# A change to a kernel

A Trainium2 kernel in raw Bass. Each change is traced through the code before it is run; then its result is given, and at the end why.

## The inputs

The reference program's inputs, by name, type and shape:

~~~text
x: float32 [4, 512, 512]
ctx_512: float32 [4, 512, 128]
mask_SxS2_bk1: bool [512, 512]
mask_BxS2_bf0: bool [4, 512]
g_xattn: float32 [1]
g_ffn: float32 [1]
L0_xattn_Wq: float32 [128, 128]
L0_xattn_bq: float32 [128]
L0_xattn_Wk: float32 [128, 128]
L0_xattn_bk: float32 [128]
L0_ffn_Wg: float32 [8, 512]
L0_ffn_W1: float32 [8, 256, 512]
L0_ffn_W2: float32 [8, 512, 256]
L0_ffn_W3: float32 [8, 256, 512]
L0_ffn_bias: float32 [8]
~~~

## The kernel

This version passes the check below. Parts that the changes do not touch are left out, as marked.

~~~python
from contextlib import ExitStack
import concourse.bass as bass
from concourse import mybir
F32 = mybir.dt.float32
F32R = mybir.dt.float32r
BF16 = mybir.dt.bfloat16
U8 = mybir.dt.uint8
ALU = mybir.AluOpType
ACT = mybir.ActivationFunctionType
AX_X = mybir.AxisListType.X
ds = bass.ds
P = 128
EPS = 1e-5
TOP_K = 2
MASKED = -1e30
LOWEST = -1e29
def flamingo_gated_block(nc, x, ctx_t, wqk_t, bqk, gains_bias, attn_mask, key_mask, wg_t, experts, out):
    B, S, D = x.shape
    E = experts.shape[0]
    KC = D // P
    NT = S // P
    PIECES = experts.shape[2]
    FC = PIECES // 3
    PARTS = 3
# ... lines 25 to 27 left out
    SCALING = float(P) ** -0.5
    assert (B, S, D, E, FC) == (4, 512, 512, 8, 2)
    with ExitStack() as ctx:
# ... lines 31 to 34 left out
        def sem(name):
            return ctx.enter_context(nc.semaphore(name))
        acc = sb("acc", [P, B * NT * D])
        xt_hi = sb("xt_hi", [P, B * GRP], F32R)
        xt_lo = sb("xt_lo", [P, B * GRP], F32R)
        w_hi = sb("w_hi", [P, 2, PIECES, D], F32R)
        w_lo = sb("w_lo", [P, 2, PIECES, D], F32R)
        w_raw = sb("w_raw", [P, PIECES, D])
        g_hi = sb("g_hi", [P, 2, FC, S], F32R)
        g_lo = sb("g_lo", [P, 2, FC, S], F32R)
        th = sb("th", [P, FC, S])
        gate = sb("gate", [P, FC, S])
        ctx_sb = sb("ctx_sb", [P, S])
        wqk_sb = sb("wqk_sb", [P, 2 * P])
        bqk_sb = sb("bqk_sb", [P, 2])
        q_sb = sb("q_sb", [P, S])
        k_sb = sb("k_sb", [P, S])
        attn_neg = sb("attn_neg", [P, NT, S], BF16)
        key_u8 = sb("key_u8", [P, B * S], U8)
        key_neg = sb("key_neg", [P, S], BF16)
        neg = sb("neg", [P, 2, S], BF16)
        prob = sb("prob", [P, 2, S])
        xn = sb("xn", [P, D])
        xt_f32 = sb("xt_f32", [P, KC, P])
        ident = sb("ident", [P, P])
        attn_u8 = gate[:, 0, :].bitcast(U8).rearrange("p (t s) -> p t s", t=NT)
        bn1 = sb("bn1", [P, NT, 6])
        mv1 = sb("mv1", [P, NT, 2])
        ve1 = sb("ve1", [P, NT])
        rstd1 = sb("rstd1", [P, NT])
        rs1 = sb("rs1", [P, NT])
        zmax = sb("zmax", [P, NT])
        nbias = sb("nbias", [P, NT])
        psum_row = sb("psum_row", [P, NT])
        rden = sb("rden", [P, NT])
        rgain = sb("rgain", [P, NT])
# ... lines 71 to 76 left out
        minus_half = sb("minus_half", [P, NT])
        gb_sb = sb("gb_sb", [P, 2 + E])
        tg = sb("tg", [P, 2])
        half_gain = sb("half_gain", [P, 1])
        wg_sb = sb("wg_sb", [P, KC, E])
        lg = sb("lg", [P, NT, E])
        lt = sb("lt", [P, NT, E])
        sig = sb("sig", [P, NT, E])
        sc = sb("sc", [P, NT, E])
        before = sb("before", [P, E, E], BF16)
        above = sb("above", [P, NT, E, E], BF16)
        ties = sb("ties", [P, NT, E, E], BF16)
        rank = sb("rank", [P, NT, E])
        picked = sb("picked", [P, NT, E])
        wsum = sb("wsum", [P, NT])
        wrec = sb("wrec", [P, NT])
        wts = sb("wts", [P, B * NT * E])
        ps_h = [[psum(f"ps_h{m}_{c}") for c in range(FC)] for m in (1, 3)]
        ps_o = [psum(f"ps_o{i}") for i in range(2)]
        ps_s = psum("ps_s")
        ps_t = psum("ps_t")
# ... lines 98 to 104 stand in the diff
        s_ctx_in = sem("s_ctx_in")
        s_x_in = sem("s_x_in")
        s_w_in = [sem(f"s_w_in{part}") for part in range(PARTS)]
        s_out = sem("s_out")
        s_zero = sem("s_zero")
        s_ident = sem("s_ident")
        s_half = sem("s_half")
        s_attn_neg = sem("s_attn_neg")
        s_neg = sem("s_neg")
        s_rstd1 = sem("s_rstd1")
# ... lines 115 to 117 left out
        s_xlo = sem("s_xlo")
        s_glo = sem("s_glo")
        s_whi = sem("s_whi")
        s_wlo = sem("s_wlo")
        s_proj = sem("s_proj")
# ... lines 123 to 128 stand in the diff
        s_tg = sem("s_tg")
        s_qk = sem("s_qk")
        s_exp = sem("s_exp")
        s_sq = sem("s_sq")
        s_xn = sem("s_xn")
        s_xt32 = sem("s_xt32")
        s_xhi = sem("s_xhi")
# ... lines 136 to 138 left out
        s_bn1 = sem("s_bn1")
        s_mv1 = sem("s_mv1")
        s_ve1 = sem("s_ve1")
        s_rs1 = sem("s_rs1")
# ... lines 143 to 145 left out
        s_rden = sem("s_rden")
        s_rgain = sem("s_rgain")
        s_x1 = sem("s_x1")
        s_nmean = sem("s_nmean")
        s_key_neg = sem("s_key_neg")
        s_lg = sem("s_lg")
# ... lines 152 to 166 stand in the diff
        def _(sp):
            def load_ctx(b):
                sp.dma_start(ctx_sb[:], ctx_t[ds(b, 1)].rearrange("a p n -> p (a n)")).then_inc(s_ctx_in, 16)
            def load_x(b):
                sp.dma_start(acc[:, ds(b * (NT * D), NT * D)].rearrange("p (t n) -> p t n", t=NT),
                             x[ds(b, 1)].rearrange("a (t p) n -> p (a t) n", p=P)).then_inc(s_x_in, 16)
            def load_w(e, part):
                a, z = 2 * part, 2 * part + 2
                sp.dma_start(w_raw[:, a:z, :], experts[ds(e, 1), :, a:z, :].rearrange("a p m n -> p (a m) n")).then_inc(
# ... lines 176 to 183 stand in the diff
                    sp.dma_start(key_u8[:], key_mask.partition_broadcast(P)).then_inc(s_masks_in, 16)
                    sp.dma_start(attn_u8, attn_mask.rearrange("(t p) n -> p t n", p=P)).then_inc(s_masks_in, 16)
            load_w(0, 0)
            load_w(0, 1)
            sp.dma_start(wg_sb[:], wg_t).then_inc(s_wg_in, 16)
            load_w(0, 2)
            load_x(1)
            sp.wait_ge(s_proj, 2)
# ... lines 192 to 209 stand in the diff
                             acc[:, ds(tile * D, D)]).then_inc(s_out, 16)
            with sp.Fori(0, B) as g:
                for t in range(NT):
                    sp.wait_ge(s_acc, (g + B * (E - 1)) * NT + t + 1)
                    store_tile(g * NT + t, t)
            sp.wait_ge(s_out, 16 * B * NT)
        @block.gpsimd
        def _(pool):
            def wait_apart(done, value):
                pool.wait_ge(done, value)
                if not isinstance(value, int):
                    pool.sem_inc(s_apart_pool, 1)
# ... lines 222 to 233 stand in the diff
                wait_apart(s_sq, tile + 1)
                pool.tensor_scalar(ve2[:, col], sqsum2[:, col], 1.0 / D, EPS, ALU.mult, ALU.add).then_inc(s_ve2, 1)
                pool.wait_ge(s_ve2, tile + 1)
                pool.tensor_tensor(rstd2[:, col], ve2[:, col], minus_half[:, col], ALU.pow).then_inc(s_rstd2, 1)
                pool.wait_ge(s_rstd2, tile + 1)
                pool.tensor_tensor(shift2[:, col], rstd2[:, col], nmean2[:, col], ALU.mult).then_inc(s_shift2, 1)
            def split_x_lo(b, t):
                tile = b * NT + t
                pool.wait_ge(s_xhi, tile + 1)
# ... lines 243 to 256 stand in the diff
                a, z = 2 * part, 2 * part + 2
                wait_apart(s_w_in[part], 16 * (e + 1))
                pool.tensor_copy(w_hi[:, slot, a:z, :], w_raw[:, a:z, :]).then_inc(s_whi, 1)
                split_w_lo(e, slot, part)
            pool.memset(ident[:], 0.0).then_inc(s_zero, 1)
            pool.memset(before[:], 1.0).then_inc(s_zero, 1)
            pool.memset(minus_half[:], -0.5).then_inc(s_half, 1)
            pool.wait_ge(s_zero, 2)
            pool.affine_select(out=ident[:], in_=ident[:], compare_op=ALU.not_equal, fill=1.0, base=0,
                               pattern=[[-1, P]], channel_multiplier=1).then_inc(s_ident, 1)
# ... lines 267 to 278 stand in the diff
            rstd_second(0, 1)
            split_x_lo(0, 0)
            rstd_second(0, 2)
# ... lines 282 to 306 stand in the diff
            def pair(b):
                masks(b + 1, 0)
                rstd_first(b + 1)
                masks(b + 1, 1)
                masks(b + 1, 2)
                rstd_second(b + 1, 0)
                split_g_lo(2 * b, 0, 0)
                masks(b + 1, 3)
                rstd_second(b + 1, 1)
                split_g_lo(2 * b, 0, 1)
                split_x_lo(b + 1, 0)
                split_x_lo(b + 1, 1)
                rstd_second(b + 1, 2)
                split_g_lo(2 * b + 1, 1, 0)
                split_x_lo(b + 1, 2)
                rstd_second(b + 1, 3)
                split_g_lo(2 * b + 1, 1, 1)
                split_x_lo(b + 1, 3)
            with pool.Fori(1, B - 1) as b:
# ... lines 326 to 329 left out
            pool.wait_ge(s_h3, FC * (n + 1))
# ... lines 331 to 335 left out
            split_w(2, 0, 2)
            def expert(e, slot, loads_next):
                for g in range(B):
                    n = B * e + g
                    if loads_next and g > 0:
                        if g == 1:
                            wait_apart(s_o, NT * B * e)
                        split_w(e + 1, 1 - slot, g - 1)
                    split_g_lo(n, g % 2, 0)
                    split_g_lo(n, g % 2, 1)
            with pool.Fori(1, E // 2 - 1) as p:
                for slot in range(2):
                    expert(2 * p + slot, slot, True)
            expert(E - 2, 0, True)
            expert(E - 1, 1, False)
        @block.scalar
        def _(act):
            def wait_apart(done, value):
                act.wait_ge(done, value)
                if not isinstance(value, int):
                    act.sem_inc(s_apart_act, 1)
            def project(b, i, bank=ps_s):
                act.wait_ge(s_proj, 2 * b + i + 1)
                act.activation((q_sb, k_sb)[i][:], bank[:], ACT.Identity,
# ... lines 360 to 371 stand in the diff
                if not (isinstance(tile, int) and tile < 1):
                    act.wait_ge(s_xpose, tile)
# ... lines 374 to 389 stand in the diff
            def hidden_tanh(n, c):
                k = n * FC + c
                act.wait_ge(s_h1, k + 1)
                if not (isinstance(k, int) and k < FC):
                    act.wait_ge(s_gate, k - FC + 1)
                act.activation(th[:, c, :], ps_h[0][c][:], ACT.Tanh, scale=0.5).then_inc(s_th, 1)
            def split_g_hi(n, par, c):
                k = n * FC + c
                act.wait_ge(s_prod, k + 1)
                if not (isinstance(n, int) and n < 2):
                    act.wait_ge(s_o, NT * (n - 1))
                act.copy(g_hi[:, par, c, :], gate[:, c, :]).then_inc(s_ghi, 1)
            def split_w_hi(slot, part):
# ... lines 403 to 449 stand in the diff
            normed(1, 2)
            exponentials(1, 3)
            split_g_hi(1, 1, 0)
            hidden_tanh(1, 1)
            squares(1, 3)
            split_g_hi(1, 1, 1)
            transposed(1, 2)
            normed(1, 3)
            transposed(1, 3)
            def pair(b):
# ... lines 460 to 462 left out
                project(b + 1, 1, ps_t)
                hidden_tanh(n, 0)
                exponentials(b + 1, 0)
                split_g_hi(n, 0, 0)
                squares(b + 1, 0)
                exponentials(b + 1, 1)
                normed(b + 1, 0)
                hidden_tanh(n, 1)
                squares(b + 1, 1)
                split_g_hi(n, 0, 1)
# ... lines 473 to 485 left out
                split_g_hi(n + 1, 1, 1)
                transposed(b + 1, 3)
            with act.Fori(1, B - 1) as b:
                pair(b)
            router_tanh(B - 1)
            def hidden(n, par):
                hidden_tanh(n, 0)
                split_g_hi(n, par, 0)
                hidden_tanh(n, 1)
                split_g_hi(n, par, 1)
            with act.Fori(B - 1, B * E // 2) as u:
                hidden(2 * u, 0)
                hidden(2 * u + 1, 1)
        @block.vector
        def _(dve):
            def wait_apart(done, value):
                dve.wait_ge(done, value)
                if not isinstance(value, int):
                    dve.sem_inc(s_apart_dve, 1)
            def key_mask_row(b):
                if isinstance(b, int) and b < 1:
                    dve.wait_ge(s_masks_in, 32)
                else:
                    dve.wait_ge(s_neg, NT * b)
# ... lines 510 to 573 stand in the diff
                    dve.wait_ge(s_lt, b)
                dve.tensor_copy(lg[:, t, :], bank[:, 0:E]).then_inc(s_lg, 1)
            def router(b):
                step = [0]
# ... lines 578 to 581 left out
                full = [P, NT, E, E]
                dve.wait_ge(s_lt, b + 1)
                done(dve.tensor_scalar(sig[:], lt[:], 0.5, 0.5, ALU.mult, ALU.add))
                gate_bias = gb_sb[:, 2:2 + E].unsqueeze(1).to_broadcast([P, NT, E])
                done(dve.tensor_tensor(sc[:], sig[:], gate_bias, ALU.add))
# ... lines 587 to 590 left out
                done(dve.tensor_tensor(ties[:], ties[:], before[:].unsqueeze(1).to_broadcast(full), ALU.mult))
                done(dve.tensor_tensor(above[:], above[:], ties[:], ALU.add))
                done(dve.tensor_reduce(rank[:], above[:], AX_X, ALU.add))
                done(dve.scalar_tensor_tensor(out=picked[:], in0=rank[:], scalar=float(TOP_K), in1=sig[:],
                                              op0=ALU.is_lt, op1=ALU.mult))
                done(dve.tensor_reduce(wsum[:], picked[:], AX_X, ALU.add))
                done(dve.reciprocal(wrec[:], wsum[:]))
                dve.scalar_tensor_tensor(out=wts[:, ds(b * (NT * E), NT * E)].rearrange("p (t e) -> p t e", t=NT),
                                         in0=picked[:], scalar=half_gain[:],
                                         in1=wrec[:].unsqueeze(2).to_broadcast([P, NT, E]),
                                         op0=ALU.mult, op1=ALU.mult).then_inc(s_wts, 1)
            def gated(n, c):
                k = n * FC + c
                dve.wait_ge(s_th, k + 1)
                if not (isinstance(k, int) and k < FC):
                    dve.wait_ge(s_glo, k - FC + 1)
                dve.scalar_tensor_tensor(out=gate[:, c, :], in0=th[:, c, :], scalar=1.0, in1=ps_h[0][c][:],
                                         op0=ALU.add, op1=ALU.mult).then_inc(s_gate, 1)
            def times_h3(n, c):
                k = n * FC + c
                dve.wait_ge(s_h3, k + 1)
                dve.wait_ge(s_gate, k + 1)
                dve.tensor_tensor(gate[:, c, :], gate[:, c, :], ps_h[1][c][:], ALU.mult).then_inc(s_prod, 1)
            def add_output(n, e, g, t):
                dve.wait_ge(s_o, n * NT + t + 1)
                row = acc[:, ds((g * NT + t) * D, D)]
# ... lines 617 to 654 stand in the diff
            gated(1, 0)
            scores(1, 3)
            times_h3(1, 0)
            residual(1, 3)
# ... lines 659 to 669 left out
            def pair(b):
                n = 2 * b
                key_mask_row(b + 1)
                first_stats(b + 1)
                gated(n, 0)
                masked_scores(b + 1, 0)
                first_scale(b + 1)
                bias(b + 1, 0)
# ... lines 678 to 723 left out
            for t in range(NT):
                add_output(LAST, E - 1, B - 1, t)
        @block.tensor
        def _(pe):
            def project(b, i, bank=ps_s):
                pe.wait_ge(s_ctx_in, 16 * (b + 1))
                if i == 0 and not (isinstance(b, int) and b == 0):
                    pe.wait_ge(s_z, NT * b)
                pe.matmul(bank[:], wqk_sb[:, i * P:(i + 1) * P], ctx_sb[:], start=True,
                          stop=True).then_inc(s_proj, 1)
            def scores(b, t, bank=ps_s, skipped=0):
                pe.wait_ge(s_qk, 2 * b + 2)
                if t > 0 and bank is ps_s and not (isinstance(b, int) and b == 0):
                    pe.wait_ge(s_z, b * NT + t - skipped)
                pe.matmul(bank[:], q_sb[:, t * P:(t + 1) * P], k_sb[:], start=True,
                          stop=True).then_inc(s_scores, 1)
            def transpose(b, t, bank=ps_t):
                tile = b * NT + t
                pe.wait_ge(s_xn, tile + 1)
                if not (isinstance(b, int) and b == 0):
                    pe.wait_ge(s_lg, tile)
                for k in range(KC):
                    mm = pe.transpose(bank[:, k * P:(k + 1) * P], xn[:, k * P:(k + 1) * P], ident[:])
                mm.then_inc(s_xpose, 1)
            def logits(b, t, bank=ps_t):
# ... lines 749 to 755 stand in the diff
                kk = n * FC + c
                if not (isinstance(n, int) and n == 0):
                    pe.wait_ge((s_gate, s_prod)[m], kk - FC + 1)
                a, size = (0, S) if half is None else (half * (S // 2), S // 2)
                bank = ps_h[m][c][:, a:a + size]
                for k in range(KC):
                    w = slice(k * P, (k + 1) * P)
                    hi = w_hi[:, slot, 2 * c + m, w]
                    lo = w_lo[:, slot, 2 * c + m, w]
                    x_hi = xt_hi[:, ds(g * GRP + (k * S + a), size)]
                    x_lo = xt_lo[:, ds(g * GRP + (k * S + a), size)]
# ... lines 767 to 774 stand in the diff
                    pe.wait_ge(s_glo, FC * (n + 1))
                if not (isinstance(n, int) and n == 0 and t < 2):
                    pe.wait_ge(s_acc, n * NT + t - 1)
                bank = ps_o[t % 2]
                tok = slice(t * P, (t + 1) * P)
                for c in range(FC):
                    pe.matmul(bank[:], g_hi[:, par, c, tok], w_hi[:, slot, 2 * FC + c, :],
                              start=(c == 0), stop=False)
                    pe.matmul(bank[:], g_hi[:, par, c, tok], w_lo[:, slot, 2 * FC + c, :],
                              start=False, stop=False)
# ... lines 785 to 792 stand in the diff
            scores(0, 1, first_s[1])
# ... lines 794 to 839 stand in the diff
            logits(1, 2)
            output(0, 0, 0, 2)
# ... lines 842 to 848 stand in the diff
                pe.wait_ge(s_xlo, NT * (b + 1))
                project(b + 1, 0)
                pe.wait_ge(s_lg, NT * (b + 1))
                project(b + 1, 1, ps_t)
                hidden(n, 0, b, 0, 0)
                scores(b + 1, 0)
                hidden(n, 0, b, 0, 1)
                scores(b + 1, 1)
                hidden(n, 0, b, 1, 0)
                hidden(n, 0, b, 1, 1)
# ... lines 859 to 861 left out
                scores(b + 1, 2)
# ... lines 863 to 867 left out
                hidden(n + 1, 1, b, 0, 0)
                scores(b + 1, 3)
                hidden(n + 1, 1, b, 0, 1)
                transpose(b + 1, 2)
                hidden(n + 1, 1, b, 1, 0)
                logits(b + 1, 2)
                hidden(n + 1, 1, b, 1, 1)
# ... lines 875 to 880 left out
            with pe.Fori(1, B - 1) as b:
                pair(b)
            pe.wait_ge(s_xhi, NT * B)
            pe.wait_ge(s_xlo, NT * B)
            def unit(n, slot, g, prev_n, prev_par, prev_slot):
                for c in range(FC):
                    hidden(n, slot, g, c, 0)
                    hidden(n, slot, g, c, 1)
                for t in range(NT):
                    output(prev_n, prev_par, prev_slot, t)
            unit(2 * B - 2, 0, B - 1, 2 * B - 3, 1, 1)
            unit(2 * B - 1, 1, B - 1, 2 * B - 2, 0, 0)
# ... lines 893 to 901 stand in the diff
            for t in range(NT):
                output(LAST, 1, 1, t)
def kernel(x, ctx_512, mask_SxS2_bk1, mask_BxS2_bf0, g_xattn, g_ffn, L0_xattn_Wq, L0_xattn_bq, L0_xattn_Wk,
# ... lines 905 to 909 left out
    B, S, D = x.shape
    E, F, _ = L0_ffn_W1.shape
    fc, kc = F // P, D // P
    def hidden_layout(w):
        w = np.asarray(w).reshape(E, fc, P, kc, P).transpose(0, 4, 1, 3, 2)
        return w.reshape(E, P, fc, 1, D)
    w13 = np.concatenate([hidden_layout(L0_ffn_W1), hidden_layout(L0_ffn_W3)], axis=3).reshape(E, P, 2 * fc, D)
    w2 = np.asarray(L0_ffn_W2).reshape(E, D, fc, P).transpose(0, 3, 2, 1)
    arrays = {
# ... lines 919 to 921 left out
        "bqk": np.stack([np.asarray(L0_xattn_bq), np.asarray(L0_xattn_bk)], axis=1),
        "gains_bias": np.concatenate([np.asarray(g_xattn), np.asarray(g_ffn), np.asarray(L0_ffn_bias)]),
# ... lines 924 to 936 left out
~~~

## The check

Each version is built for the chip and then run in the instruction-level simulator with its race detector on. The run must end, and the outputs must be finite and agree with the reference within bounds. A version can fail by a data race, a semaphore race, a deadlock, NaN or inf, wrong values, a read of memory that it has not written, or a refusal by the build. The simulator fills memory that was never written with NaN and refuses most reads of bytes that still belong to an earlier tile.

## Change 1, to the kernel above

~~~diff
--- before.py
+++ after.py
@@ -98,7 +98,8 @@
         first_s = [ps_o[1], ps_s, ps_o[0], ps_o[1]]
         first_t = [ps_t, ps_s, ps_o[0], ps_o[1]]
         s_wqk_in = sem("s_wqk_in")
-        s_const = sem("s_const")
+        s_bqk_in = sem("s_bqk_in")
+        s_gains_in = sem("s_gains_in")
         s_wg_in = sem("s_wg_in")
         s_x0_in = [sem(f"s_x0_in{t}") for t in range(NT)]
         s_masks_in = sem("s_masks_in")
@@ -123,6 +124,7 @@
         s_scores = sem("s_scores")
         s_xpose = sem("s_xpose")
         s_logits = sem("s_logits")
+        s_first = sem("s_first")
         s_h1 = sem("s_h1")
         s_h3 = sem("s_h3")
         s_o = sem("s_o")
@@ -152,15 +154,29 @@
         s_rt = sem("s_rt")
         s_wts = sem("s_wts")
         s_hg = sem("s_hg")
-        s_wlo0 = sem("s_wlo0")
+        s_whi01 = sem("s_whi01")
+        s_wlo01 = sem("s_wlo01")
         s_gate = sem("s_gate")
         s_prod = sem("s_prod")
         s_acc = sem("s_acc")
         s_apart_dve = sem("s_apart_dve")
         s_apart_pool = sem("s_apart_pool")
         s_apart_act = sem("s_apart_act")
-        def wlo_count(e, part):
-            return 3 * e + (part - 1)
+        def split_count(e, part):
+            if isinstance(e, int) and e < 2:
+                return e + 1
+            return PARTS * (e - 1) + part
+        def scale_count(b, t):
+            return 1 if isinstance(b, int) and b == 0 and t == 0 else b + 2
+        def row_buffer(b, t):
+            if isinstance(b, int) and b == 0 and t >= 2:
+                return th[:, t - 2, :]
+            return prob[:, t % 2, :]
+        def transposed_f32(b, t):
+            if isinstance(b, int) and b == 0 and t < 2:
+                return gate[:, t, :].rearrange("p (k s) -> p k s", k=KC)
+            return xt_f32[:]
+        WARM = (5, 12)
         RT = 10
         block = ctx.enter_context(nc.Block())
         @block.sync
@@ -176,8 +192,8 @@
                     s_w_in[part], 16)
             sp.dma_start(wqk_sb[:], wqk_t).then_inc(s_wqk_in, 16)
             load_ctx(0)
-            sp.dma_start(bqk_sb[:], bqk).then_inc(s_const, 16)
-            sp.dma_start(gb_sb[:], gains_bias.partition_broadcast(P)).then_inc(s_const, 16)
+            sp.dma_start(bqk_sb[:], bqk).then_inc(s_bqk_in, 16)
+            sp.dma_start(gb_sb[:], gains_bias.partition_broadcast(P)).then_inc(s_gains_in, 16)
             for t in range(NT):
                 sp.dma_start(acc[:, t * D:(t + 1) * D], x[0, t * P:(t + 1) * P, :]).then_inc(s_x0_in[t], 16)
                 if t == 0:
@@ -192,18 +208,25 @@
             load_ctx(1)
             for part in range(PARTS):
                 if part < 2:
-                    sp.wait_ge(s_wlo0, part + 1)
+                    sp.wait_ge(s_wlo01, part + 1)
+                    sp.wait_ge(s_first, part + 1)
                 else:
-                    sp.wait_ge(s_wlo, wlo_count(0, part))
+                    sp.wait_ge(s_wlo, split_count(0, part))
                 load_w(1, part)
             with sp.Fori(2, B) as b:
                 sp.wait_ge(s_x_in, 16 * b - 16)
                 load_x(b)
                 sp.wait_ge(s_proj, 2 * b)
                 load_ctx(b)
-            with sp.Fori(2, E) as e:
+            for part in range(PARTS):
+                if part < 2:
+                    sp.wait_ge(s_wlo01, 2 + part + 1)
+                else:
+                    sp.wait_ge(s_wlo, split_count(1, part))
+                load_w(2, part)
+            with sp.Fori(3, E) as e:
                 for part in range(PARTS):
-                    sp.wait_ge(s_wlo, wlo_count(e - 1, part))
+                    sp.wait_ge(s_wlo, split_count(e - 1, part))
                     load_w(e, part)
             def store_tile(tile, t):
                 sp.dma_start(out[ds(tile, 1)].rearrange("a p n -> p (a n)"),
@@ -222,12 +245,14 @@
             def masks(b, t):
                 tile = b * NT + t
                 pool.wait_ge(s_key_neg, b + 1)
+                if isinstance(b, int) and b == 0:
+                    pool.wait_ge(s_attn_neg, t + 1)
                 if not (isinstance(tile, int) and tile < 2):
                     pool.wait_ge(s_zmax, tile - 1)
                 pool.tensor_tensor(neg[:, t % 2, :], attn_neg[:, t, :], key_neg[:], ALU.add).then_inc(s_neg, 1)
-            def rstd_first(b):
-                pool.wait_ge(s_ve1, b + 1)
-                pool.tensor_tensor(rstd1[:], ve1[:], minus_half[:], ALU.pow).then_inc(s_rstd1, 1)
+            def rstd_first(b, a=0, z=NT):
+                pool.wait_ge(s_ve1, scale_count(b, z - 1))
+                pool.tensor_tensor(rstd1[:, a:z], ve1[:, a:z], minus_half[:, a:z], ALU.pow).then_inc(s_rstd1, 1)
             def rstd_second(b, t):
                 tile = b * NT + t
                 col = slice(t, t + 1)
@@ -243,14 +268,14 @@
                 cols = (slice(None), slice(None), slice(t * P, (t + 1) * P))
                 hi = xt_hi[:, ds(b * GRP, GRP)].rearrange("p (k s) -> p k s", k=KC)[cols]
                 lo = xt_lo[:, ds(b * GRP, GRP)].rearrange("p (k s) -> p k s", k=KC)[cols]
-                pool.tensor_tensor(lo, xt_f32[:], hi.bitcast(F32), ALU.subtract).then_inc(s_xlo, 1)
+                pool.tensor_tensor(lo, transposed_f32(b, t), hi.bitcast(F32), ALU.subtract).then_inc(s_xlo, 1)
             def split_g_lo(n, par, c):
                 pool.wait_ge(s_ghi, n * FC + c + 1)
                 pool.tensor_tensor(g_lo[:, par, c, :], gate[:, c, :], g_hi[:, par, c, :].bitcast(F32),
                                    ALU.subtract).then_inc(s_glo, 1)
             def split_w_lo(e, slot, part):
                 a, z = 2 * part, 2 * part + 2
-                pool.wait_ge(s_whi, PARTS * e + part + 1)
+                pool.wait_ge(s_whi, split_count(e, part))
                 pool.tensor_tensor(w_lo[:, slot, a:z, :], w_raw[:, a:z, :], w_hi[:, slot, a:z, :].bitcast(F32),
                                    ALU.subtract).then_inc(s_wlo, 1)
             def split_w(e, slot, part):
@@ -267,12 +292,10 @@
             pool.affine_select(out=before[:], in_=before[:], compare_op=ALU.is_gt, fill=0.0, base=0,
                                pattern=[[1, E], [-1, E]], channel_multiplier=0).then_inc(s_ident, 1)
             pool.wait_ge(s_half, 1)
-            pool.wait_ge(s_masks_in, 32)
-            pool.tensor_scalar(attn_neg[:], attn_u8, MASKED, 1.0, ALU.mult, ALU.mult).then_inc(s_attn_neg, 1)
-            pool.wait_ge(s_attn_neg, 1)
+            rstd_first(0, 0, 1)
             masks(0, 0)
-            rstd_first(0)
             masks(0, 1)
+            rstd_first(0, 1, NT)
             masks(0, 2)
             rstd_second(0, 0)
             masks(0, 3)
@@ -282,25 +305,23 @@
             split_x_lo(0, 1)
             rstd_second(0, 3)
             split_x_lo(0, 2)
+            rstd_first(1)
+            masks(1, 0)
             split_x_lo(0, 3)
-            masks(1, 0)
-            rstd_first(1)
             masks(1, 1)
-            split_w_lo(0, 0, 2)
             masks(1, 2)
             rstd_second(1, 0)
-            split_w_lo(1, 1, 0)
+            split_w_lo(0, 0, 2)
             rstd_second(1, 1)
-            split_w_lo(1, 1, 1)
             split_g_lo(0, 0, 0)
             masks(1, 3)
             split_g_lo(0, 0, 1)
+            split_x_lo(1, 0)
             rstd_second(1, 2)
-            split_x_lo(1, 0)
+            split_x_lo(1, 1)
             split_w_lo(1, 1, 2)
-            split_x_lo(1, 1)
+            rstd_second(1, 3)
             split_g_lo(1, 1, 0)
-            rstd_second(1, 3)
             split_g_lo(1, 1, 1)
             split_x_lo(1, 2)
             split_x_lo(1, 3)
@@ -360,12 +381,12 @@
                                bias=bqk_sb[:, i:i + 1]).then_inc(s_qk, 1)
             def exponentials(b, t):
                 act.wait_ge(s_nb, b * NT + t + 1)
-                act.activation(prob[:, t % 2, :], prob[:, t % 2, :], ACT.Exp, bias=nbias[:, t:t + 1],
+                act.activation(row_buffer(b, t), row_buffer(b, t), ACT.Exp, bias=nbias[:, t:t + 1],
                                scale=rs1[:, t:t + 1], accum_out=psum_row[:, t:t + 1]).then_inc(s_exp, 1)
             def squares(b, t):
                 tile = b * NT + t
                 wait_apart(s_nmean, tile + 1)
-                act.activation(prob[:, t % 2, :], acc[:, ds(tile * D, D)], ACT.Square,
+                act.activation(row_buffer(b, t), acc[:, ds(tile * D, D)], ACT.Square,
                                bias=nmean2[:, t:t + 1], accum_out=sqsum2[:, t:t + 1]).then_inc(s_sq, 1)
             def normed(b, t):
                 tile = b * NT + t
@@ -374,16 +395,23 @@
                 wait_apart(s_shift2, tile + 1)
                 act.activation(xn[:], acc[:, ds(tile * D, D)], ACT.Identity, bias=shift2[:, t:t + 1],
                                scale=rstd2[:, t:t + 1]).then_inc(s_xn, 1)
-            def transposed(b, t, bank=ps_t):
+            def transposed_whole(b, t, bank=ps_t):
                 tile = b * NT + t
                 act.wait_ge(s_xpose, tile + 1)
-                if not (isinstance(tile, int) and tile < 1):
+                if not (isinstance(tile, int) and tile < 3):
                     act.wait_ge(s_logits, tile)
                     act.wait_ge(s_xlo, tile)
-                src = bank[:].rearrange("p (k s) -> p k s", k=KC)
-                act.copy(xt_f32[:], src).then_inc(s_xt32, 1)
+                act.copy(transposed_f32(b, t), bank[:].rearrange("p (k s) -> p k s", k=KC)).then_inc(s_xt32, 1)
+            def transposed_hi(b, t, bank=ps_t):
                 act.copy(xt_hi[:, ds(b * GRP, GRP)].rearrange("p (k s) -> p k s", k=KC)[:, :, t * P:(t + 1) * P],
-                         src).then_inc(s_xhi, 1)
+                         bank[:].rearrange("p (k s) -> p k s", k=KC)).then_inc(s_xhi, 1)
+            def transposed(b, t, bank=ps_t):
+                transposed_whole(b, t, bank)
+                transposed_hi(b, t, bank)
+            def attention_mask(t):
+                if t == 0:
+                    act.wait_ge(s_masks_in, 32)
+                act.activation(attn_neg[:, t, :], attn_u8[:, t, :], ACT.Copy, scale=MASKED).then_inc(s_attn_neg, 1)
             def router_tanh(b):
                 act.wait_ge(s_lg, NT * (b + 1))
                 act.activation(lt[:], lg[:], ACT.Tanh, scale=0.5).then_inc(s_lt, 1)
@@ -403,47 +431,48 @@
                 a, z = 2 * part, 2 * part + 2
                 act.wait_ge(s_w_in[part], 16 * (slot + 1))
                 act.copy(w_hi[:, slot, a:z, :], w_raw[:, a:z, :]).then_inc(s_whi, 1)
-            act.wait_ge(s_const, 32)
+            act.wait_ge(s_gains_in, 16)
             act.activation(tg[:], gb_sb[:, 0:2], ACT.Tanh).then_inc(s_tg, 1)
+            act.wait_ge(s_bqk_in, 16)
             project(0, 0)
             project(0, 1, ps_o[0])
+            for t in range(NT):
+                attention_mask(t)
             exponentials(0, 0)
-            split_w_hi(0, 0)
             exponentials(0, 1)
             squares(0, 0)
-            split_w_hi(0, 1)
-            normed(0, 0)
             exponentials(0, 2)
             squares(0, 1)
-            transposed(0, 0)
+            normed(0, 0)
+            exponentials(0, 3)
+            transposed_whole(0, 0)
             normed(0, 1)
-            exponentials(0, 3)
             squares(0, 2)
-            transposed(0, 1, first_t[1])
+            transposed_hi(0, 0)
+            transposed_whole(0, 1, first_t[1])
             normed(0, 2)
+            squares(0, 3)
+            transposed_hi(0, 1, first_t[1])
+            transposed(0, 2, first_t[2])
+            normed(0, 3)
+            transposed(0, 3, first_t[3])
             project(1, 0)
             project(1, 1, ps_t)
-            squares(0, 3)
-            transposed(0, 2, first_t[2])
-            normed(0, 3)
-            split_w_hi(0, 2)
-            transposed(0, 3, first_t[3])
             exponentials(1, 0)
-            split_w_hi(1, 0)
             exponentials(1, 1)
             squares(1, 0)
-            split_w_hi(1, 1)
+            split_w_hi(0, 2)
+            hidden_tanh(0, 0)
+            squares(1, 1)
             normed(1, 0)
             router_tanh(0)
-            hidden_tanh(0, 0)
-            squares(1, 1)
+            exponentials(1, 2)
+            split_g_hi(0, 0, 0)
             hidden_tanh(0, 1)
-            split_g_hi(0, 0, 0)
-            exponentials(1, 2)
-            split_g_hi(0, 0, 1)
             transposed(1, 0)
             normed(1, 1)
             squares(1, 2)
+            split_g_hi(0, 0, 1)
             hidden_tanh(1, 0)
             split_w_hi(1, 2)
             transposed(1, 1)
@@ -510,64 +539,77 @@
                 dve.tensor_scalar(key_neg[:], key_u8[:, ds(b * S, S)], MASKED, None,
                                   ALU.mult).then_inc(s_key_neg, 1)
             def first_stats(b):
-                if isinstance(b, int) and b == 0:
-                    for t in range(NT):
-                        dve.wait_ge(s_x0_in[t], 16)
-                        dve.bn_stats(bn1[:, t, :], acc[:, t * D:(t + 1) * D]).then_inc(s_bn1, 1)
-                        if t == 1:
-                            key_mask_row(0)
-                else:
-                    wait_apart(s_x_in, 16 * b)
-                    for t in range(NT):
-                        dve.bn_stats(bn1[:, t, :], acc[:, ds((b * NT + t) * D, D)]).then_inc(s_bn1, 1)
+                wait_apart(s_x_in, 16 * b)
                 for t in range(NT):
+                    dve.bn_stats(bn1[:, t, :], acc[:, ds((b * NT + t) * D, D)]).then_inc(s_bn1, 1)
+                first_variance(b)
+            def first_variance(b, a=0, z=NT):
+                for t in range(a, z):
                     wait_apart(s_bn1, b * NT + t + 1)
                     dve.bn_aggr(mv1[:, t, :], bn1[:, t, :]).then_inc(s_mv1, 1)
-                dve.wait_ge(s_mv1, NT * (b + 1))
-                dve.tensor_scalar(ve1[:], mv1[:, :, 1], EPS, None, ALU.add).then_inc(s_ve1, 1)
-            def first_scale(b):
-                dve.wait_ge(s_rstd1, b + 1)
-                dve.tensor_scalar(rs1[:], rstd1[:], SCALING, None, ALU.mult).then_inc(s_rs1, 1)
-            def masked_scores(b, t, bank=ps_s):
+                dve.wait_ge(s_mv1, NT * b + z)
+                dve.tensor_scalar(ve1[:, a:z], mv1[:, a:z, 1], EPS, None, ALU.add).then_inc(s_ve1, 1)
+            def batch0_stats(t):
+                dve.wait_ge(s_x0_in[t], 16)
+                dve.bn_stats(bn1[:, t, :], acc[:, t * D:(t + 1) * D]).then_inc(s_bn1, 1)
+            def first_scale(b, a=0, z=NT):
+                dve.wait_ge(s_rstd1, scale_count(b, z - 1))
+                dve.tensor_scalar(rs1[:, a:z], rstd1[:, a:z], SCALING, None, ALU.mult).then_inc(s_rs1, 1)
+            def weighted_scores(b, t, bank=ps_s):
                 tile = b * NT + t
                 dve.wait_ge(s_scores, tile + 1)
-                if not (isinstance(tile, int) and tile < 2):
+                if not (isinstance(b, int) and b == 0):
                     dve.wait_ge(s_sq, tile - 1)
-                dve.scalar_tensor_tensor(out=prob[:, t % 2, :], in0=acc[:, ds(tile * D, D)],
+                dve.scalar_tensor_tensor(out=row_buffer(b, t), in0=acc[:, ds(tile * D, D)],
                                          scalar=mv1[:, t, 0:1], in1=bank[:], op0=ALU.subtract,
                                          op1=ALU.mult).then_inc(s_z, 1)
+            def row_maximum(b, t):
+                tile = b * NT + t
                 dve.wait_ge(s_z, tile + 1)
                 wait_apart(s_neg, tile + 1)
-                dve.tensor_tensor_reduce(prob[:, t % 2, :], prob[:, t % 2, :], neg[:, t % 2, :], 1.0, LOWEST,
+                dve.tensor_tensor_reduce(row_buffer(b, t), row_buffer(b, t), neg[:, t % 2, :], 1.0, LOWEST,
                                          ALU.add, ALU.max, zmax[:, t:t + 1]).then_inc(s_zmax, 1)
+            def masked_scores(b, t, bank=ps_s):
+                weighted_scores(b, t, bank)
+                row_maximum(b, t)
             def bias(b, t):
                 dve.wait_ge(s_zmax, b * NT + t + 1)
-                dve.wait_ge(s_rs1, b + 1)
+                dve.wait_ge(s_rs1, scale_count(b, t))
                 dve.scalar_tensor_tensor(out=nbias[:, t:t + 1], in0=zmax[:, t:t + 1], scalar=-1.0,
                                          in1=rs1[:, t:t + 1], op0=ALU.mult, op1=ALU.mult).then_inc(s_nb, 1)
             def scores(b, t, bank=ps_s):
                 masked_scores(b, t, bank)
                 bias(b, t)
-            def split_first_w_lo(part):
+            def split_w(e, part):
                 a, z = 2 * part, 2 * part + 2
-                dve.wait_ge(s_whi, part + 1)
-                dve.tensor_tensor(w_lo[:, 0, a:z, :], w_raw[:, a:z, :], w_hi[:, 0, a:z, :].bitcast(F32),
-                                  ALU.subtract).then_inc(s_wlo0, 1)
-            def residual(b, t):
+                dve.wait_ge(s_w_in[part], 16 * (e + 1))
+                dve.tensor_copy(w_hi[:, e, a:z, :], w_raw[:, a:z, :]).then_inc(s_whi01, 1)
+                dve.wait_ge(s_whi01, 2 * e + part + 1)
+                dve.tensor_tensor(w_lo[:, e, a:z, :], w_raw[:, a:z, :], w_hi[:, e, a:z, :].bitcast(F32),
+                                  ALU.subtract).then_inc(s_wlo01, 1)
+            def inverse_sum(b, t):
+                dve.wait_ge(s_exp, b * NT + t + 1)
+                dve.reciprocal(rden[:, t:t + 1], psum_row[:, t:t + 1]).then_inc(s_rden, 1)
+            def row_gain(b, t):
+                dve.wait_ge(s_rden, b * NT + t + 1)
+                dve.tensor_scalar(rgain[:, t:t + 1], rden[:, t:t + 1], tg[:, 0:1], None,
+                                  ALU.mult).then_inc(s_rgain, 1)
+            def add_attention(b, t):
                 tile = b * NT + t
                 row = acc[:, ds(tile * D, D)]
-                dve.wait_ge(s_exp, tile + 1)
-                dve.reciprocal(rden[:, t:t + 1], psum_row[:, t:t + 1]).then_inc(s_rden, 1)
-                dve.wait_ge(s_rden, tile + 1)
-                dve.tensor_scalar(rgain[:, t:t + 1], rden[:, t:t + 1], tg[:, 0:1], None,
-                                  ALU.mult).then_inc(s_rgain, 1)
                 dve.wait_ge(s_rgain, tile + 1)
-                dve.scalar_tensor_tensor(out=row, in0=prob[:, t % 2, :], scalar=rgain[:, t:t + 1], in1=row,
+                dve.scalar_tensor_tensor(out=row, in0=row_buffer(b, t), scalar=rgain[:, t:t + 1], in1=row,
                                          op0=ALU.mult, op1=ALU.add,
                                          accum_out=sum2[:, t:t + 1]).then_inc(s_x1, 1)
-                dve.wait_ge(s_x1, tile + 1)
+            def minus_mean(b, t):
+                dve.wait_ge(s_x1, b * NT + t + 1)
                 dve.tensor_scalar(nmean2[:, t:t + 1], sum2[:, t:t + 1], -1.0 / D, None,
                                   ALU.mult).then_inc(s_nmean, 1)
+            def residual(b, t):
+                inverse_sum(b, t)
+                row_gain(b, t)
+                add_attention(b, t)
+                minus_mean(b, t)
             def logits(b, t, bank=ps_t):
                 dve.wait_ge(s_logits, b * NT + t + 1)
                 if t == 0 and not (isinstance(b, int) and b < 1):
@@ -617,38 +659,63 @@
                 dve.scalar_tensor_tensor(out=row, in0=ps_o[t % 2][:],
                                          scalar=wts[:, ds((g * NT + t) * E + e, 1)], in1=row,
                                          op0=ALU.mult, op1=ALU.add).then_inc(s_acc, 1)
+            batch0_stats(0)
+            first_variance(0, 0, 1)
+            key_mask_row(0)
+            batch0_stats(1)
+            batch0_stats(2)
+            weighted_scores(0, 0, first_s[0])
+            batch0_stats(3)
+            row_maximum(0, 0)
+            first_scale(0, 0, 1)
+            bias(0, 0)
+            first_variance(0, 1, NT)
+            weighted_scores(0, 1, first_s[1])
             dve.wait_ge(s_tg, 1)
             dve.tensor_scalar(half_gain[:], tg[:, 1:2], 0.5, None, ALU.mult).then_inc(s_hg, 1)
-            first_stats(0)
-            masked_scores(0, 0, first_s[0])
-            first_scale(0)
-            bias(0, 0)
-            scores(0, 1, first_s[1])
-            residual(0, 0)
-            split_first_w_lo(0)
-            scores(0, 2, first_s[2])
-            residual(0, 1)
-            split_first_w_lo(1)
-            scores(0, 3, first_s[3])
-            residual(0, 2)
+            inverse_sum(0, 0)
+            row_gain(0, 0)
+            first_scale(0, 1, NT)
+            row_maximum(0, 1)
+            bias(0, 1)
+            add_attention(0, 0)
+            minus_mean(0, 0)
+            weighted_scores(0, 2, first_s[2])
+            inverse_sum(0, 1)
+            row_gain(0, 1)
+            row_maximum(0, 2)
+            bias(0, 2)
+            add_attention(0, 1)
+            minus_mean(0, 1)
+            weighted_scores(0, 3, first_s[3])
+            inverse_sum(0, 2)
+            row_gain(0, 2)
+            row_maximum(0, 3)
+            bias(0, 3)
+            add_attention(0, 2)
+            minus_mean(0, 2)
+            split_w(0, 0)
+            residual(0, 3)
+            split_w(0, 1)
+            key_mask_row(1)
+            first_stats(1)
             logits(0, 0)
-            key_mask_row(1)
-            residual(0, 3)
             logits(0, 1, first_t[1])
-            first_stats(1)
             first_scale(1)
+            split_w(1, 0)
             logits(0, 2, first_t[2])
             dve.wait_ge(s_hg, 1)
             dve.wait_ge(s_ident, 2)
             scores(1, 0)
             logits(0, 3, first_t[3])
+            split_w(1, 1)
             scores(1, 1, ps_t)
             residual(1, 0)
             gated(0, 0)
             residual(1, 1)
             times_h3(0, 0)
+            scores(1, 2)
             gated(0, 1)
-            scores(1, 2)
             times_h3(0, 1)
             residual(1, 2)
             logits(1, 0)
@@ -749,7 +816,7 @@
                 pe.wait_ge(s_xt32, b * NT + t + 1)
                 pe.wait_ge(s_xhi, b * NT + t + 1)
                 for k in range(KC):
-                    mm = pe.matmul(bank[:, 0:E], xt_f32[:, k, :], wg_sb[:, k, :], start=(k == 0),
+                    mm = pe.matmul(bank[:, 0:E], transposed_f32(b, t)[:, k, :], wg_sb[:, k, :], start=(k == 0),
                                    stop=(k == KC - 1))
                 mm.then_inc(s_logits, 1)
             def hidden(n, slot, g, c, m, half=None):
@@ -767,8 +834,21 @@
                     pe.matmul(bank, hi, x_hi, start=(k == 0), stop=False)
                     pe.matmul(bank, hi, x_lo, start=False, stop=False)
                     mm = pe.matmul(bank, lo, x_hi, start=False, stop=(k == KC - 1))
-                if half != 0:
-                    mm.then_inc((s_h1, s_h3)[m], 1)
+                mm.then_inc((s_h1, s_h3)[m], 1)
+            def first_hidden(t, c):
+                if t == 0:
+                    pe.wait_ge(s_w_in[c], 16)
+                if c == 0:
+                    pe.wait_ge(s_xt32, t + 1)
+                for m in range(2):
+                    for k in range(KC):
+                        mm = pe.matmul(ps_h[m][c][:, t * P:(t + 1) * P], w_raw[:, 2 * c + m, k * P:(k + 1) * P],
+                                       transposed_f32(0, t)[:, k, :], start=(k == 0), stop=(k == KC - 1))
+                if t == 1:
+                    mm.then_inc(s_first, 1)
+            def keep_clock(count):
+                for i in range(count):
+                    pe.matmul(ps_h[1][1][:, 0:P], ident[:], ident[:], start=True, stop=True)
             def output(n, par, slot, t):
                 if t == 0:
                     pe.wait_ge(s_ghi, FC * (n + 1))
@@ -785,8 +865,9 @@
                     mm = pe.matmul(bank[:], g_lo[:, par, c, tok], w_hi[:, slot, 2 * FC + c, :],
                                    start=False, stop=(c == FC - 1))
                 mm.then_inc(s_o, 1)
+            pe.wait_ge(s_ident, 2)
+            keep_clock(WARM[0])
             pe.wait_ge(s_wqk_in, 16)
-            pe.wait_ge(s_ident, 2)
             project(0, 0)
             project(0, 1, ps_o[0])
             scores(0, 0, first_s[0])
@@ -794,46 +875,46 @@
             scores(0, 2, first_s[2])
             pe.wait_ge(s_z, 1)
             scores(0, 3, first_s[3])
+            keep_clock(WARM[1])
             pe.wait_ge(s_wg_in, 16)
             transpose(0, 0)
+            first_hidden(0, 0)
+            transpose(0, 1, first_t[1])
+            first_hidden(0, 1)
             logits(0, 0)
-            transpose(0, 1, first_t[1])
+            first_hidden(1, 0)
+            transpose(0, 2, first_t[2])
+            first_hidden(1, 1)
             logits(0, 1, first_t[1])
+            transpose(0, 3, first_t[3])
             pe.wait_ge(s_lg, 2)
             project(1, 0)
-            pe.wait_ge(s_xlo, 2)
-            pe.wait_ge(s_wlo0, 1)
-            hidden(0, 0, 0, 0, 0, half=0)
             project(1, 1, ps_t)
-            transpose(0, 2, first_t[2])
-            hidden(0, 0, 0, 0, 1, half=0)
             logits(0, 2, first_t[2])
-            pe.wait_ge(s_wlo0, 2)
-            hidden(0, 0, 0, 1, 0, half=0)
-            transpose(0, 3, first_t[3])
             scores(1, 0)
-            hidden(0, 0, 0, 1, 1, half=0)
+            scores(1, 1, ps_t)
             logits(0, 3, first_t[3])
-            scores(1, 1, ps_t)
+            pe.wait_ge(s_wlo01, 2)
             pe.wait_ge(s_xlo, 4)
             hidden(0, 0, 0, 0, 0, half=1)
             hidden(0, 0, 0, 0, 1, half=1)
             scores(1, 2, skipped=1)
             hidden(0, 0, 0, 1, 0, half=1)
             hidden(0, 0, 0, 1, 1, half=1)
-            pe.wait_ge(s_wlo, wlo_count(1, 0))
+            pe.wait_ge(s_wlo01, 3)
             hidden(1, 1, 0, 0, 0)
             pe.wait_ge(s_z, NT + 2)
             transpose(1, 0)
             hidden(1, 1, 0, 0, 1)
             logits(1, 0)
             scores(1, 3)
-            pe.wait_ge(s_wlo, wlo_count(1, 1))
+            pe.wait_ge(s_wlo01, 4)
             hidden(1, 1, 0, 1, 0)
             transpose(1, 1)
             hidden(1, 1, 0, 1, 1)
             logits(1, 1)
             pe.wait_ge(s_lg, 4)
+            pe.wait_ge(s_wlo, split_count(0, 2))
             output(0, 0, 0, 0)
             transpose(1, 2)
             output(0, 0, 0, 1)
@@ -842,7 +923,7 @@
             transpose(1, 3)
             output(0, 0, 0, 3)
             logits(1, 3)
-            pe.wait_ge(s_wlo, wlo_count(1, 2))
+            pe.wait_ge(s_wlo, split_count(1, 2))
             def pair(b):
                 n = 2 * b
                 pe.wait_ge(s_xhi, NT * (b + 1))
@@ -893,9 +974,9 @@
             with pe.Fori(1, E // 2) as p:
                 for slot in range(2):
                     n = p * (2 * B) + slot * B
-                    pe.wait_ge(s_wlo, wlo_count(p * 2 + slot, 1))
+                    pe.wait_ge(s_wlo, split_count(p * 2 + slot, 1))
                     unit(n, slot, 0, n - 1, 1, 1 - slot)
-                    pe.wait_ge(s_wlo, wlo_count(p * 2 + slot, 2))
+                    pe.wait_ge(s_wlo, split_count(p * 2 + slot, 2))
                     unit(n + 1, slot, 1, n, 0, slot)
                     unit(n + 2, slot, 2, n + 1, 1, slot)
                     unit(n + 3, slot, 3, n + 2, 0, slot)
~~~

### Trace

1. Hunks in order.
- Semaphores: `s_const` becomes `s_bqk_in` and `s_gains_in`; `s_first` is added; `s_wlo0` becomes `s_whi01`/`s_wlo01`.
- Helpers: `split_count`, `scale_count`, `row_buffer` (`th` for batch 0, t ≥ 2), `transposed_f32` (`gate` for batch 0, t < 2).
- SP: gates for `load_w(1)` and `load_w(2)`; the loop starts at 3.
- Pool: attention mask conversion removed, `rstd_first` ranged, order changed.
- ACT: mask conversion added, `transposed` split in two, parts 0 and 1 of the weight split removed, order changed.
- DVE: statistics, scores and residual cut up; `split_w` added.
- PE: `first_hidden` and `keep_clock` into `ps_h`; `half=0` calls removed; `hidden` always increments.

2. Weight counts. DVE calls `split_w` as (0,0), (0,1), (1,0), (1,1), so `s_wlo01` goes 1 to 4. Its inner wait `2 * e + part + 1` gives 1, 2, 3, 4. `s_whi` receives ACT's part 2 of experts 0 and 1 (1, 2). Pool's expert 2 then gives 3, 4, 5 against `PARTS * (e - 1) + part` = 3, 4, 5, and expert 7 ends at 20. `s_wlo` has the same sequence. The increments by ACT and by Pool cannot mix, because Pool waits for `s_whi` 2 in `split_w_lo(1, 1, 2)` first.

3. Can a load overwrite `w_raw` too soon? `first_hidden` reads pieces 2c and 2c+1, which is part c. `load_w(1, c)` waits for `s_first` c+1, which comes from the last matmul of (t=1, c), and for `s_wlo01` c+1. Matmuls complete in program order, so t=0 and m=0 are covered. `load_w(2, 0..1)` waits for 3 and 4, and part 2 waits for `s_wlo` 2. The SP loop at e=3 waits for 3, 4, 5 and at e=7 for 15, 16, 17, which matches step 2. No overwrite is left open.

4. `gate` now holds three things. ACT reads `attn_u8` (2048 bytes in `gate[:, 0, :]`), then `transposed_whole(0, 0)` writes those bytes. Between them stands `exponentials(0, 3)`, waiting for `s_nb` 4. That comes after `s_zmax` 4, `s_neg` 4 and `pool.wait_ge(s_attn_neg, t + 1)` at 4, so every mask read is complete.
The next writer is `gated(0, 0)`, behind `s_th` 1 and `s_h1` 1. PE issues that matmul after `pe.wait_ge(s_xlo, 4)` and after every `first_hidden` and the logits that read `gate`. Both rows are free by then.

5. `th` as a score row: `weighted_scores(0, 2)` and `(0, 3)` write it, exp and `squares` rewrite it, and `add_attention` reads it. `hidden_tanh(0, 0)` comes after `normed(0, 3)`, which waits for `s_shift2` 4, behind `s_sq` 4. `squares(0, 3)` itself waited for `s_nmean` 4. Dropping the `s_sq` wait in batch 0 leaves four distinct rows. In batch 1, tiles 4 and 5 wait for `s_sq` 3 and 4, past the users of `prob` (1, 2); tile 6 waits for 5. These orders hold.

6. `xt_f32`: its first use is tile 2, so skipping the waits for tile < 3 is harmless. Tile 3 waits for `s_logits` 3 and `s_xlo` 3. Pool waits only for `s_xhi`, whose copy follows the whole copy on ACT, a strict FIFO queue; the numbers stay in order 0, 1, 2, 3 for both halves. `logits` waits for both counts before it overwrites the source bank.

7. Ranged statistics. `s_ve1`, `s_rstd1` and `s_rs1` count 1 for column 0, 2 for columns 1 to 3, and 3 for batch 1. `scale_count` returns 1, 2 and b+2 = 3. `first_variance(0, 1, NT)` waits for `s_bn1` 2 to 4 and `s_mv1` 4; `weighted_scores(0, 1)` follows it, so `mv1` is written. `bias(0, 1)` follows `first_scale(0, 1, NT)`. `rs1` is rewritten in batch 1 after `residual(0, 3)` waited for `s_exp` 4.

8. PSUM. `keep_clock` writes `ps_h[1][1]` columns 0 to 127 from `ident`, after `s_ident` 2, and nobody reads it before `first_hidden` overwrites it with `start`. The fp32 groups of `first_hidden` each finish before another starts. Does `hidden(..., half=1)` with `start` damage columns 0 to 255? The Trainium skill's PSUM page says that `first_mm` clears bits over the bank and leaves data, and no later matmul adds to those columns. Tiles 0 and 1 fill 0 to 255, and half 1 fills 256 to 511, with the same piece index `2 * c + m`. The unconditional increment runs once per (n, c, m), because no `half=0` call is printed.
Shared banks: `ps_s` goes scores(0,1), transpose(0,1), logits(0,1), and then project(1,0) after `s_lg` 2. `ps_t` is released by the same wait. `ps_o[1]` is reused by scores(0,3) after `s_z` 1 and by transpose(0,3) after `s_xn` 4. Output waits for `s_lg` 4.

9. Deadlock in batch 0. PE's `transpose(0, 2)` needs `s_xn` 3 and comes after `logits(0, 0)` (`s_xhi` 1) and `first_hidden(1, 0)` (`s_xt32` 2). ACT issues both copies before `normed(0, 2)`. ACT's `transposed(0, 3)` needs `s_logits` 3, so PE must pass `s_lg` 2, `project(1, 0)` and `project(1, 1)`. Those need DVE's `logits(0, 1)`, which follows `first_stats(1)`, and `s_ctx_in` 32; neither needs tile 3 transposed. `first_scale(1)` needs Pool past `split_x_lo(0, 2)`, hence `s_xhi` 3, which ACT gives before tile 3. No cycle here.

10. Deadlock in batch 1. DVE's `gated(0, 0)` needs `hidden_tanh(0, 0)`, which ACT issues after `squares(1, 0)`, fed by `residual(1, 0)`. `squares(1, 1)` needs `residual(1, 1)`, which comes after `gated(0, 0)`. `exponentials(1, 2)` needs `scores(1, 2)`, now ahead of `gated(0, 1)`, and PE's matching matmul waits for `s_z` 5. `hidden_tanh(0, 1)` then frees `gated(0, 1)`. Pool's `rstd_second(1, 3)` before `split_g_lo(1, 1, 0)` needs `s_sq` 8. ACT reaches that through `s_prod` 3, `s_gate` 2 and `s_nmean` 8; of Pool's counts `gated(1, 0)` itself waits only for `s_glo` 1, already given. `split_w_hi(1, 2)` needs the load gated by `s_wlo` 1, which Pool gave earlier. It proceeds. Some DVE lines of this prologue and some Pool lines before `split_w(2, 0, 2)` are left out.

11. Operands and inputs. ACT reads uint8 and writes bf16 with an immediate scale in SBUF; the values are 0 or -1e30, as before. The DVE copy to F32R has the same form as Pool's. `tg` is read by DVE after `s_tg`, itself after `s_gains_in`; `bqk_sb` is waited for before `project`. `key_neg` of batch 1 is written after `s_neg` 4. No new SBUF tensor is made.

12. Weighing: no fault was found. The riskiest new access is ACT's write of `gate` over the mask bytes and its later replacement by `gated`; `exponentials(0, 3)` closes the first and `pe.wait_ge(s_xlo, 4)` the second. The doubt left lies in the unprinted lines and in the long reordering. The forecast is a pass.

Verdict before the run: it passes the check (chance of passing: 86 in 100).

### Result

The version passed the check.

## Why change 1 passed

A near version deadlocked:

~~~text
DeadlockException: Deadlock detected!
simulate(): machine quiescent with 11 timeline(s) still parked — deadlock:
  Core 0: ACT waits for DVE, DVE waits for ACT.
  The program has branches, so an instruction said to be still to come may never run.
  Core 0: ACT is stuck at I-782 (Activation, kernel.py:384): s_nb (Sem152) is 6 and must be >= 7. DVE I-1268 (TensorScalarPtr, kernel.py:578) would add 1, but comes 7 instructions after I-1259, where DVE is stuck; 5 more instructions would add to it.
[cut]
~~~

From that version to this one:

~~~diff
--- before.py
+++ after.py
@@ -715,6 +715,6 @@
             residual(1, 1)
             times_h3(0, 0)
+            scores(1, 2)
             gated(0, 1)
-            scores(1, 2)
             times_h3(0, 1)
             residual(1, 2)
~~~

The weak place is the loop between ACT and DVE at batch 1, tile 2. In this version ACT issues `exponentials(1, 2)` before `hidden_tanh(0, 1)`. The first waits for `s_nb` 7, which only `bias(1, 2)`, inside DVE's `scores(1, 2)`, supplies. DVE's `gated(0, 1)` waits for `s_th` 2, which only `hidden_tanh(0, 1)` supplies. DVE must therefore issue `scores(1, 2)` before `gated(0, 1)`, and it does.

The near version has those two calls the other way round. Its message fits: four biases of batch 0 plus `scores(1, 0)` and `scores(1, 1)` make `s_nb` 6, and ACT needs 7. The missing increment, I-1268, comes after I-1259, where DVE is stuck; that is likely the `s_th` wait of `gated(0, 1)`.

The kernel before the change also had `gated(0, 1)` first, but there ACT issued `hidden_tanh(0, 1)` before `exponentials(1, 2)`, so no cycle arose.

The moved call's other inputs arrive: PE's `scores(1, 2, skipped=1)` needs `s_z` 5, `masks(1, 2)` needs `s_zmax` 5, and `s_sq` 5 comes from `squares(1, 0)`. The deciding rule comes from the code: each engine's stream stops at its first unmet wait, so program orders and waits must form no cycle.

The trace in hindsight. The forecast was right. Step 10 decided it: "`exponentials(1, 2)` needs `scores(1, 2)`, now ahead of `gated(0, 1)`", followed by the release through `hidden_tanh(0, 1)`. That is the very order the near version lacks. Step 12 ranks the reuse of `gate` as riskiest and does not return to this cycle, though its closing lines hold.

Recounted, `s_wlo01` runs to 4, expert 7 ends at 20, the SP loop waits for 15, 16, 17 at e=7, and tile 6 waits for `s_sq` 5. Step 10 left open some unprinted DVE and Pool lines, and step 8's "no `half=0` call is printed" rests on the printed lines; the pass settles both for the simulator. Nothing here was run on a chip.

To carry over. When one engine's prologue is reordered so that a wait moves ahead of an increment another engine needs, check that the other engine issues the matching producer before its own wait on that increment.
